# DLRM tower: feature transposes through TensorE taken in fp32, lookup jobs named by explicit tables, prologue table loads and stash evacuation reordered

A Trainium2 kernel in raw Bass, reviewed for correctness before it was run.

## The reference

~~~python
import numpy as np
import jax
import jax.numpy as jnp
def _softmax(x, axis=-1):
    return jax.nn.softmax(x, axis=axis)
def _gelu(x):
    return jax.nn.gelu(x, approximate=True)
def _silu(x):
    return jax.nn.silu(x)
def _sigmoid(x):
    return jax.nn.sigmoid(x)
def _layernorm(x, axis=-1, eps=1e-05):
    m = jnp.mean(x, axis=axis, keepdims=True)
    v = jnp.var(x, axis=axis, keepdims=True)
    return (x - m) / jnp.sqrt(v + eps)
def _scatter_add(tgt, idx, src, axis=0):
    return tgt.at[idx].add(src)
def _segment_sum(src, seg, n):
    return jax.ops.segment_sum(src, seg, n)
kernel_name = 'mk_dlrm_tower_d1_rec_r8_4f7285'
def setup_inputs(seed: int=0):
    np.random.seed(seed)
    _w = jnp.asarray
    def _rec_inputs():
        import jax
        import jax.numpy as jnp
        _tk = jax.random.key(seed)
        ids = jnp.stack([jax.random.randint(jax.random.fold_in(_tk, 200 + f), (2048,), 0, v, jnp.int32) for f, v in enumerate([1250, 125000, 1250, 1000, 1250, 1000, 1250, 1250, 1250, 1250, 1000, 1250, 1000, 12500, 1250, 1000, 1000, 1250, 1000, 12500, 12500, 1250, 1250, 12500, 12500, 12500])], axis=1)
        tbl_0 = 0.05 * jax.random.normal(jax.random.fold_in(_tk, 500 + 0), (1250, 128), jnp.float32)
        tbl_1 = 0.05 * jax.random.normal(jax.random.fold_in(_tk, 500 + 1), (125000, 128), jnp.float32)
        tbl_2 = 0.05 * jax.random.normal(jax.random.fold_in(_tk, 500 + 2), (1250, 128), jnp.float32)
        tbl_3 = 0.05 * jax.random.normal(jax.random.fold_in(_tk, 500 + 3), (1000, 128), jnp.float32)
        tbl_4 = 0.05 * jax.random.normal(jax.random.fold_in(_tk, 500 + 4), (1250, 128), jnp.float32)
        tbl_5 = 0.05 * jax.random.normal(jax.random.fold_in(_tk, 500 + 5), (1000, 128), jnp.float32)
        tbl_6 = 0.05 * jax.random.normal(jax.random.fold_in(_tk, 500 + 6), (1250, 128), jnp.float32)
        tbl_7 = 0.05 * jax.random.normal(jax.random.fold_in(_tk, 500 + 7), (1250, 128), jnp.float32)
        tbl_8 = 0.05 * jax.random.normal(jax.random.fold_in(_tk, 500 + 8), (1250, 128), jnp.float32)
        tbl_9 = 0.05 * jax.random.normal(jax.random.fold_in(_tk, 500 + 9), (1250, 128), jnp.float32)
        tbl_10 = 0.05 * jax.random.normal(jax.random.fold_in(_tk, 500 + 10), (1000, 128), jnp.float32)
        tbl_11 = 0.05 * jax.random.normal(jax.random.fold_in(_tk, 500 + 11), (1250, 128), jnp.float32)
        tbl_12 = 0.05 * jax.random.normal(jax.random.fold_in(_tk, 500 + 12), (1000, 128), jnp.float32)
        tbl_13 = 0.05 * jax.random.normal(jax.random.fold_in(_tk, 500 + 13), (12500, 128), jnp.float32)
        tbl_14 = 0.05 * jax.random.normal(jax.random.fold_in(_tk, 500 + 14), (1250, 128), jnp.float32)
        tbl_15 = 0.05 * jax.random.normal(jax.random.fold_in(_tk, 500 + 15), (1000, 128), jnp.float32)
        tbl_16 = 0.05 * jax.random.normal(jax.random.fold_in(_tk, 500 + 16), (1000, 128), jnp.float32)
        tbl_17 = 0.05 * jax.random.normal(jax.random.fold_in(_tk, 500 + 17), (1250, 128), jnp.float32)
        tbl_18 = 0.05 * jax.random.normal(jax.random.fold_in(_tk, 500 + 18), (1000, 128), jnp.float32)
        tbl_19 = 0.05 * jax.random.normal(jax.random.fold_in(_tk, 500 + 19), (12500, 128), jnp.float32)
        tbl_20 = 0.05 * jax.random.normal(jax.random.fold_in(_tk, 500 + 20), (12500, 128), jnp.float32)
        tbl_21 = 0.05 * jax.random.normal(jax.random.fold_in(_tk, 500 + 21), (1250, 128), jnp.float32)
        tbl_22 = 0.05 * jax.random.normal(jax.random.fold_in(_tk, 500 + 22), (1250, 128), jnp.float32)
        tbl_23 = 0.05 * jax.random.normal(jax.random.fold_in(_tk, 500 + 23), (12500, 128), jnp.float32)
        tbl_24 = 0.05 * jax.random.normal(jax.random.fold_in(_tk, 500 + 24), (12500, 128), jnp.float32)
        tbl_25 = 0.05 * jax.random.normal(jax.random.fold_in(_tk, 500 + 25), (12500, 128), jnp.float32)
        _rk = jax.random.fold_in(_tk, 7)
        r_dense_features = -0.000520686 + 1.00062 * jax.random.normal(jax.random.fold_in(_rk, 101), (2048, 128), jnp.float32)
        W_top1 = 0.0405887 * jax.random.normal(jax.random.fold_in(_tk, 801), (607, 512), jnp.float32)
        W_top2 = 0.0441942 * jax.random.normal(jax.random.fold_in(_tk, 802), (512, 256), jnp.float32)
        W_top3 = 0.0625 * jax.random.normal(jax.random.fold_in(_tk, 803), (256, 1), jnp.float32)
        b_top1 = jnp.zeros((512,), jnp.float32)
        b_top2 = jnp.zeros((256,), jnp.float32)
        return (r_dense_features, ids, tbl_0, tbl_1, tbl_2, tbl_3, tbl_4, tbl_5, tbl_6, tbl_7, tbl_8, tbl_9, tbl_10, tbl_11, tbl_12, tbl_13, tbl_14, tbl_15, tbl_16, tbl_17, tbl_18, tbl_19, tbl_20, tbl_21, tbl_22, tbl_23, tbl_24, tbl_25, W_top1, b_top1, W_top2, b_top2, W_top3)
    r_dense_features, ids, tbl_0, tbl_1, tbl_2, tbl_3, tbl_4, tbl_5, tbl_6, tbl_7, tbl_8, tbl_9, tbl_10, tbl_11, tbl_12, tbl_13, tbl_14, tbl_15, tbl_16, tbl_17, tbl_18, tbl_19, tbl_20, tbl_21, tbl_22, tbl_23, tbl_24, tbl_25, W_top1, b_top1, W_top2, b_top2, W_top3 = _rec_inputs()
    def _L0_rec_setup():
        import jax, jax.numpy as jnp
        import numpy as np
        F = 26
        N = F + 1
        _TRIU_I, _TRIU_J = np.triu_indices(N, k=1)
        key = jax.random.key(seed)
        k1, k2 = jax.random.split(key)
        B, D = (2048, 128)
        dense_features = jax.random.normal(k1, (B, D), dtype=jnp.float32)
        sparse_features = jax.random.normal(k2, (B, F, D), dtype=jnp.float32)
        return {'dense_features': dense_features, 'sparse_features': sparse_features}
    _L0_rec_all = _L0_rec_setup()
    _L0_rec_in = {k: v for k, v in _L0_rec_all.items() if k in ()}
    del _L0_rec_all
    return {'r_dense_features': r_dense_features, 'ids': ids, 'tbl_0': tbl_0, 'tbl_1': tbl_1, 'tbl_2': tbl_2, 'tbl_3': tbl_3, 'tbl_4': tbl_4, 'tbl_5': tbl_5, 'tbl_6': tbl_6, 'tbl_7': tbl_7, 'tbl_8': tbl_8, 'tbl_9': tbl_9, 'tbl_10': tbl_10, 'tbl_11': tbl_11, 'tbl_12': tbl_12, 'tbl_13': tbl_13, 'tbl_14': tbl_14, 'tbl_15': tbl_15, 'tbl_16': tbl_16, 'tbl_17': tbl_17, 'tbl_18': tbl_18, 'tbl_19': tbl_19, 'tbl_20': tbl_20, 'tbl_21': tbl_21, 'tbl_22': tbl_22, 'tbl_23': tbl_23, 'tbl_24': tbl_24, 'tbl_25': tbl_25, 'W_top1': W_top1, 'b_top1': b_top1, 'W_top2': W_top2, 'b_top2': b_top2, 'W_top3': W_top3}
def reference(r_dense_features, ids, tbl_0, tbl_1, tbl_2, tbl_3, tbl_4, tbl_5, tbl_6, tbl_7, tbl_8, tbl_9, tbl_10, tbl_11, tbl_12, tbl_13, tbl_14, tbl_15, tbl_16, tbl_17, tbl_18, tbl_19, tbl_20, tbl_21, tbl_22, tbl_23, tbl_24, tbl_25, W_top1, b_top1, W_top2, b_top2, W_top3):
    import jax
    import jax.numpy as jnp
    def _L0_rec_ref(dense_features, sparse_features):
        import jax, jax.numpy as jnp
        import numpy as np
        F = 26
        N = F + 1
        _TRIU_I, _TRIU_J = np.triu_indices(N, k=1)
        combined = jnp.concatenate([dense_features[:, None, :], sparse_features], axis=1)
        interactions = jnp.einsum('bnd,bmd->bnm', combined, combined)
        interactions_flat = interactions[:, _TRIU_I, _TRIU_J]
        return jnp.concatenate([dense_features, interactions_flat], axis=1)
    e = jnp.stack([tbl_0[ids[:, 0]], tbl_1[ids[:, 1]], tbl_2[ids[:, 2]], tbl_3[ids[:, 3]], tbl_4[ids[:, 4]], tbl_5[ids[:, 5]], tbl_6[ids[:, 6]], tbl_7[ids[:, 7]], tbl_8[ids[:, 8]], tbl_9[ids[:, 9]], tbl_10[ids[:, 10]], tbl_11[ids[:, 11]], tbl_12[ids[:, 12]], tbl_13[ids[:, 13]], tbl_14[ids[:, 14]], tbl_15[ids[:, 15]], tbl_16[ids[:, 16]], tbl_17[ids[:, 17]], tbl_18[ids[:, 18]], tbl_19[ids[:, 19]], tbl_20[ids[:, 20]], tbl_21[ids[:, 21]], tbl_22[ids[:, 22]], tbl_23[ids[:, 23]], tbl_24[ids[:, 24]], tbl_25[ids[:, 25]]], axis=1)
    z = _L0_rec_ref(r_dense_features, e)
    z = z.reshape(z.shape[0], -1)
    h = jnp.concatenate([z, r_dense_features], axis=1)
    h = jnp.maximum(h @ W_top1 + b_top1, 0.0)
    h = jnp.maximum(h @ W_top2 + b_top2, 0.0)
    y = h @ W_top3
    return y
_drawn_inputs = setup_inputs
def setup_inputs(seed=0):
    import zlib
    import numpy as np
    out = dict(_drawn_inputs(seed))
    spreads = {'b_top1': (0.0, 0.1), 'b_top2': (0.0, 0.1)}
    factors = {}
    for name, (base, spread) in spreads.items():
        noise = np.random.default_rng([zlib.crc32(name.encode()), seed]).standard_normal(out[name].shape)
        drawn = base * np.exp(spread * noise) if base else spread * noise
        out[name] = jnp.asarray(drawn.astype(out[name].dtype))
    for name, factor in factors.items():
        out[name] = (out[name] * factor).astype(out[name].dtype)
    return out
~~~

## The kernel before

This version passed the check below.

~~~python
import concourse.bass as bass
from concourse import mybir
from contextlib import ExitStack
P = 128
QUAD = 32
def dlrm_tower_kernel(nc, dense, ids, tables, W1, b1, W2, b2, W3, y):
    fp32, fp32r, fp16, i32 = mybir.dt.float32, mybir.dt.float32r, mybir.dt.float16, mybir.dt.int32
    bf16, u16 = mybir.dt.bfloat16, mybir.dt.uint16
    ALU = mybir.AluOpType
    ACT = mybir.ActivationFunctionType
    B, D = dense.shape
    F = len(tables)
    N = F + 1
    H1, H2 = W2.shape
    TILES = B // P
    PAIRS = TILES // 2
    PAIR_ROWS = N * (N - 1) // 2
    LANES = P // QUAD
    MQ = -(-(N - 1) // LANES)
    UNITS = 4
    UG = P // LANES // UNITS
    BANK = 512
    HC1, HC2 = H1 // P, H2 // P
    LOOKUP = (13, 16, 19, 4, 6, 11, 17)
    GROUPS = ((0, 1, 2, 3), (7, 8, 9, 10), (20, 21, 22, 23), (24, 25, 26, 5), (12, 15, 18, 14))
    NG, GROUP, NL = len(GROUPS), len(GROUPS[0]), len(LOOKUP)
    assert sorted(LOOKUP + sum(GROUPS, ())) == list(range(N)) and GROUPS[0][0] == 0
    ROWS = tables[LOOKUP[0] - 1].shape[0]
    assert all(tables[n - 1].shape[0] == ROWS for n in LOOKUP)
    LC = -(-ROWS // P)
    LP = ROWS // LC
    assert LP * LC == ROWS
    JOBS = [tuple(range(x, min(x + 2, NL))) for x in range(0, NL, 2)]
    NJ = len(JOBS)
    OHB = 4
    def runs(features):
        out, a = [], 0
        while a < len(features):
            e = a + 1
            step = features[e] - features[a] if e < len(features) else 1
            while e < len(features) and step > 0 and features[e] - features[e - 1] == step:
                e += 1
            out.append((a, features[a], features[e - 1] + 1, step if e > a + 1 else 1, e - a))
            a = e
        return out
    def columns(q):
        return min(MQ, N - 1 - MQ * q)
    def rows_of_chunk(mm):
        return QUAD * sum(mm < columns(q) for q in range(LANES))
    def pair_row(n, m):
        return D + n * (2 * N - n - 1) // 2 + (m - n - 1)
    pair_runs = []
    for n in range(N - 1):
        for q in range(LANES):
            lo = max(0, n - MQ * q)
            if lo < columns(q):
                pair_runs.append((n, lo, columns(q), q))
    def uses_of(jobs):
        first = [("T", 0, k) for k in range(NG)]
        second = [("T", 1, k) for k in range(NG)]
        if not jobs:
            return first + second
        return first + [("J", 0)] + second + [("J", g) for g in range(1, NJ)]
    PRO = [("J", g) for g in range(NJ)]
    STEADY = len(uses_of(True))
    assert len(PRO) % 2 == 0 and STEADY % 2 == 0
    ctx = ExitStack()
    with ctx:
        def sb(name, shape, dt=fp32):
            return ctx.enter_context(nc.sbuf_tensor(name, shape, dt))
        def pb(name, shape):
            return ctx.enter_context(nc.psum_tensor(name, shape, fp32))
        def sem(name):
            return ctx.enter_context(nc.semaphore(name))
        ident = sb("ident", [P, P])
        ident16 = sb("ident16", [P, P], fp16)
        identb = sb("identb", [P, P], bf16)
        w_dense = sb("w_dense", [D, H1])
        w_dense2 = sb("w_dense2", [D, H1])
        w_pair = sb("w_pair", [P, MQ, H1])
        w2_sb = sb("w2_sb", [P, HC1, H2])
        w3_sb = sb("w3_sb", [P, HC2])
        b1_sb = sb("b1_sb", [P, HC1])
        b2_sb = sb("b2_sb", [P, HC2])
        stage = sb("stage", [LP, 3, LC * D])
        tab_h = sb("tab_h", [LP, NL, LC, D])
        tab_l = sb("tab_l", [LP, NL, LC, D])
        row_i = sb("row_i", [LP, LC], i32)
        row = sb("row", [LP, LC])
        ids_all = sb("ids_all", [P, TILES, F], i32)
        ids16 = sb("ids16", [P, NL, TILES], fp16)
        onehot = sb("onehot", [LP, OHB, LC, 2 * P])
        stash = sb("stash", [D, NL, 2 * P])
        idx = sb("idx", [P, 2, F], i32)
        emb = sb("emb", [P, 2, NG, GROUP, D])
        featT = sb("featT", [D, 2, P, QUAD])
        denseT = sb("denseT", [D, 2, P])
        pairs = sb("pairs", [P, MQ, P])
        h1 = sb("h1", [P, HC1, P])
        h2 = sb("h2", [P, HC2, P])
        y_sb = sb("y_sb", [P, TILES])
        ps_t = pb("ps_t", [P, 2, BANK])
        ps_g = pb("ps_g", [P, 2, UG, P])
        ps_m = pb("ps_m", [P, BANK])
        ps_id = pb("ps_id", [P, 2, 2 * P])
        s_wd, s_wp, s_w2, s_ids = sem("s_wd"), sem("s_wp"), sem("s_w2"), sem("s_ids")
        s_stage = [sem(f"s_stage{x}") for x in range(3)]
        s_gather = [[sem(f"s_gather{b}_{k}") for k in range(NG)] for b in range(2)]
        s_idx = [sem(f"s_idx{b}") for b in range(2)]
        s_dense = [sem(f"s_dense{b}") for b in range(2)]
        s_open = sem("s_open")
        s_out = sem("s_out")
        s_zero, s_zero_feat, s_ident0, s_ident, s_ident16, s_row0, s_row, s_ids16, s_wsum = (
            sem(n) for n in ("s_zero", "s_zero_feat", "s_ident0", "s_ident", "s_ident16", "s_row0", "s_row",
                             "s_ids16", "s_wsum"))
        s_tab_h, s_tab_l = sem("s_tab_h"), sem("s_tab_l")
        s_tr, s_gram, s_p1, s_p2, s_py = (sem(n) for n in ("s_tr", "s_gram", "s_p1", "s_p2", "s_py"))
        s_id, s_looked = sem("s_id"), sem("s_looked")
        s_use_v, s_use_a, s_dt = sem("s_use_v"), sem("s_use_a"), sem("s_dt")
        s_onehot, s_placed = sem("s_onehot"), sem("s_placed")
        s_gram_v, s_gram_a = sem("s_gram_v"), sem("s_gram_a")
        s_h1, s_h2, s_y = sem("s_h1"), sem("s_h2"), sem("s_y")
        block = ctx.enter_context(nc.Block())
        dense_t = dense.rearrange("(p t) d -> t p d", t=TILES)
        ids_t = ids.rearrange("(p t) f -> t p f", t=TILES)
        def unit_move(u, j, q):
            c = columns(q)
            m0 = (N - 1) * j + MQ * q
            s0 = u * UG * LANES + j
            return (pairs[QUAD * q:QUAD * (q + 1), 0:c, s0:s0 + LANES * (UG - 1) + 1:LANES]
                    .rearrange("p m g -> p g m"),
                    ps_g[QUAD * j:QUAD * (j + 1), u % 2, :, m0:m0 + c])
        def group_moves(bank, b, k):
            words = featT[:, b].bitcast(u16).rearrange("p s (f h) -> p h f s", h=2)
            halves = ps_t[:, bank, :].bitcast(u16).rearrange("p (h f s) -> p h f s", h=2, s=P)
            return [(words[:, :, f0:end:step, :], halves[:, :, a:a + n, :])
                    for a, f0, end, step, n in runs(GROUPS[k])]
        def dense_move(bank, b):
            return (denseT[:, b, :].bitcast(u16).rearrange("p (s h) -> p h s", h=2),
                    ps_t[:, bank, :].bitcast(u16).rearrange("p (h f s) -> p h f s", h=2, s=P)[:, :, 0, :])
        def stash_moves(b):
            return [(featT[:, b, :, f0:end:step].rearrange("p s f -> p f s"),
                     stash[:, a:a + n, b * P:(b + 1) * P])
                    for a, f0, end, step, n in runs(LOOKUP)]
        def job_move(bank, g):
            n = len(JOBS[g])
            return (stash[:, JOBS[g][0]:JOBS[g][0] + n, :].rearrange("p x s -> p (x s)"),
                    ps_t[:, bank, 0:n * 2 * P])
        def all_pairs(eng, pair):
            pair(0, True, True)
            with eng.Fori(1, PAIRS - 1) as i:
                pair(i, False, True)
            pair(PAIRS - 1, False, False)
        def place(use, i, jobs):
            p = uses_of(jobs).index(use)
            return p % 2, len(PRO) // 2 + STEADY // 2 * i + p // 2
        def transposed(i, b, k):
            return (2 * i + b) * NG + k + 1
        def looked_up(g, r):
            return NL * r + JOBS[g][-1] + 1
        @block.sync
        def _(sp):
            def load_tile(i, b):
                sp.dma_start(idx[:, b, :], ids_t[2 * i + b]).then_inc(s_idx[b], 16)
                sp.dma_start(emb[:, b, 0, 0, :], dense_t[2 * i + b]).then_inc(s_dense[b], 16)
            def load_table(x):
                if x >= 3:
                    sp.wait_ge(s_tab_h, x - 2)
                    sp.wait_ge(s_tab_l, x - 2)
                sp.dma_start(stage[:, x % 3, :],
                             tables[LOOKUP[x] - 1].rearrange("(p c) d -> p (c d)", c=LC)).then_inc(s_stage[x % 3], 16)
            load_tile(0, 0)
            sp.dma_start(ids_all[:], ids.rearrange("(p t) f -> p t f", t=TILES)).then_inc(s_ids, 16)
            load_table(0)
            load_table(1)
            load_tile(0, 1)
            load_table(2)
            sp.dma_start(w_dense[:], W1[0:D, :]).then_inc(s_wd, 16)
            sp.dma_start(w_dense2[:], W1[D + PAIR_ROWS:D + PAIR_ROWS + D, :]).then_inc(s_wd, 16)
            sp.wait_ge(s_zero, 1)
            share = -(-len(pair_runs) // (NL - 3))
            for z, (n, lo, hi, q) in enumerate(pair_runs):
                r = pair_row(n, 1 + MQ * q + lo)
                part = QUAD * q + n
                sp.dma_start(w_pair[part:part + 1, lo:hi, :],
                             W1[r:r + hi - lo, :].rearrange("(a r) h -> a r h", a=1)).then_inc(s_wp, 16)
                if z % share == share // 2:
                    load_table(3 + z // share)
            sp.dma_start(w2_sb[:], W2.rearrange("(c p) n -> p c n", p=P)).then_inc(s_w2, 16)
            with nc.allow_non_contiguous_dma(reason="bias and last-layer vectors, 4 bytes a partition"):
                sp.dma_start(b1_sb[:], b1.rearrange("(c p) -> p c", p=P)).then_inc(s_w2, 16)
                sp.dma_start(b2_sb[:], b2.rearrange("(c p) -> p c", p=P)).then_inc(s_w2, 16)
                sp.dma_start(w3_sb[:], W3.rearrange("(c p) o -> p (c o)", p=P)).then_inc(s_w2, 16)
            def pair(i, jobs):
                for b in range(2):
                    sp.wait_ge(s_tr, transposed(i - 1, b, NG - 1))
                    load_tile(i, b)
            with sp.Fori(1, PAIRS) as i:
                pair(i, True)
            sp.wait_ge(s_y, TILES)
            sp.dma_start(y.rearrange("(p t) o -> p (t o)", t=TILES), y_sb[:]).then_inc(s_out, 16)
            sp.wait_ge(s_out, 16)
        @block.gpsimd
        def _(pool):
            pool.memset(ident[:], 0.0).then_inc(s_ident0, 1)
            pool.wait_ge(s_ident0, 1)
            pool.affine_select(out=ident[:], in_=ident[:], compare_op=ALU.not_equal, fill=1.0, base=0,
                               pattern=[[-1, P]], channel_multiplier=1).then_inc(s_ident, 1)
            pool.iota(row_i[:], pattern=[[1, LC]], base=0, channel_multiplier=LC).then_inc(s_row0, 1)
            pool.memset(w_pair[:], 0.0).then_inc(s_zero, 1)
            def tile(i, b):
                pool.wait_ge(s_idx[b], 16 * (i + 1))
                pool.sem_inc(s_open, 1)
                for k in range(NG):
                    for x, n in enumerate(GROUPS[k]):
                        if n:
                            pool.indirect_dma_start(
                                emb[:, b, k, x, :], None, tables[n - 1][:, :],
                                bass.IndirectOffsetOnAxis(ap=idx[:, b, n - 1:n], axis=0),
                            ).then_inc(s_gather[b][k], 16)
            for b in range(2):
                tile(0, b)
            with pool.Fori(1, PAIRS) as i:
                for b in range(2):
                    tile(i, b)
        @block.vector
        def _(dve):
            nc.vector.memset(featT[:, :, :, N:QUAD], 0.0).then_inc(s_zero_feat, 1)
            dve.wait_ge(s_row0, 1)
            nc.vector.tensor_copy(row[:], row_i[:]).then_inc(s_row, 1)
            dve.wait_ge(s_ident, 1)
            nc.vector.tensor_copy(ident16[:], ident[:]).then_inc(s_ident16, 1)
            nc.vector.tensor_copy(identb[:], ident[:]).then_inc(s_ident16, 1)
            dve.wait_ge(s_ids, 16)
            for x, n in enumerate(LOOKUP):
                nc.vector.tensor_copy(ids16[:, x, :], ids_all[:, :, n - 1]).then_inc(s_ids16, 1)
            dve.wait_ge(s_row, 1)
            def one_hots(x, r):
                dve.wait_ge(s_id, NJ * r + x // 2 + 1)
                before = NL * r + x - OHB + 1 if x >= OHB else NL * (r - 1) + (x + OHB if x + OHB < NL else x) + 1
                if x >= OHB or not (isinstance(r, int) and r == 0):
                    dve.wait_ge(s_looked, before)
                for c in range(LC):
                    last = nc.vector.tensor_scalar(onehot[:, x % OHB, c, :].bitcast(fp32r), ps_id[0:LP, x % 2, :],
                                                   row[:, c:c + 1], None, ALU.is_equal)
                last.then_inc(s_onehot, 1)
            def evacuate(use, i, jobs):
                bank, _ = place(use, i, jobs)
                if bank:
                    return
                if use[0] == "J":
                    dve.wait_ge(s_looked, looked_up(use[1], i + 1))
                    dve.wait_ge(s_placed, 2 * (i + 1))
                    nc.vector.tensor_copy(*job_move(0, use[1])).then_inc(s_use_v, 1)
                    return
                _, b, k = use
                dve.wait_ge(s_tr, transposed(i, b, k))
                if k == 0:
                    nc.vector.tensor_copy(*dense_move(0, b)).then_inc(s_dt, 1)
                for move in group_moves(0, b, k):
                    last = nc.vector.tensor_copy(*move)
                last.then_inc(s_use_v, 1)
            def gram(i, b, units):
                t = 2 * i + b
                for u in units:
                    dve.wait_ge(s_gram, t * UNITS + u + 1)
                    for j in (0, 1):
                        for q in range(LANES):
                            last = nc.vector.tensor_copy(*unit_move(u, j, q))
                    last.then_inc(s_gram_v, 1)
            for g in range(NJ):
                for x in JOBS[g]:
                    one_hots(x, 0)
                for x in JOBS[g]:
                    dve.wait_ge(s_stage[x % 3], 16 * (x // 3 + 1))
                    dve.wait_ge(s_tab_h, x + 1)
                    nc.vector.tensor_tensor(tab_l[:, x].rearrange("p c d -> p (c d)").bitcast(fp32r), stage[:, x % 3, :],
                                            tab_h[:, x].rearrange("p c d -> p (c d)"), ALU.subtract).then_inc(s_tab_l, 1)
                if g % 2:
                    dve.wait_ge(s_looked, looked_up(g - 1, 0))
                    nc.vector.tensor_copy(*job_move(0, g - 1)).then_inc(s_use_v, 1)
            dve.wait_ge(s_wd, 32)
            nc.vector.tensor_tensor(w_dense[:], w_dense[:], w_dense2[:], ALU.add).then_inc(s_wsum, 1)
            def evacuate_tile(i, b, jobs, x):
                for k in range(NG):
                    evacuate(("T", b, k), i, jobs)
                    if jobs and k in (0, 2):
                        one_hots(x + k // 2, i + 1)
            def pair(i, first, jobs):
                evacuate_tile(i, 0, jobs, 0)
                if jobs:
                    one_hots(2, i + 1)
                    evacuate(("J", 0), i, jobs)
                    one_hots(3, i + 1)
                gram(i, 0, range(UNITS))
                evacuate_tile(i, 1, jobs, 4)
                if jobs:
                    evacuate(("J", 1), i, jobs)
                    one_hots(6, i + 1)
                gram(i, 1, (0, 1))
                if jobs:
                    evacuate(("J", 2), i, jobs)
                gram(i, 1, (2, 3))
                if jobs:
                    evacuate(("J", 3), i, jobs)
            all_pairs(dve, pair)
        @block.scalar
        def _(act):
            for x in range(NL):
                act.wait_ge(s_stage[x % 3], 16 * (x // 3 + 1))
                nc.scalar.copy(tab_h[:, x].rearrange("p c d -> p (c d)").bitcast(fp32r),
                               stage[:, x % 3, :]).then_inc(s_tab_h, 1)
                if x % 4 == 3:
                    g = x // 2
                    act.wait_ge(s_looked, looked_up(g, 0))
                    nc.scalar.copy(*job_move(1, g)).then_inc(s_use_a, 1)
            if NL % 4 != 0:
                act.wait_ge(s_looked, looked_up(NJ - 1, 0))
                nc.scalar.copy(*job_move(1, NJ - 1)).then_inc(s_use_a, 1)
            act.wait_ge(s_w2, 64)
            def evacuate(use, i, jobs):
                bank, _ = place(use, i, jobs)
                if not bank:
                    return
                if use[0] == "J":
                    act.wait_ge(s_looked, looked_up(use[1], i + 1))
                    act.wait_ge(s_placed, 2 * (i + 1))
                    nc.scalar.copy(*job_move(1, use[1])).then_inc(s_use_a, 1)
                    return
                _, b, k = use
                act.wait_ge(s_tr, transposed(i, b, k))
                if k == 0:
                    nc.scalar.copy(*dense_move(1, b)).then_inc(s_dt, 1)
                for move in group_moves(1, b, k):
                    last = nc.scalar.copy(*move)
                last.then_inc(s_use_a, 1)
            def gram(i, b, units):
                t = 2 * i + b
                for u in units:
                    act.wait_ge(s_gram, t * UNITS + u + 1)
                    for j in (2, 3):
                        for q in range(LANES):
                            last = nc.scalar.copy(*unit_move(u, j, q))
                    last.then_inc(s_gram_a, 1)
            def relu1(t):
                act.wait_ge(s_p1, t + 1)
                for c in range(HC1):
                    last = nc.scalar.activation(h1[:, c, :], ps_m[:, c * P:(c + 1) * P], ACT.Relu,
                                                bias=b1_sb[:, c:c + 1])
                last.then_inc(s_h1, 1)
            def relu2(t):
                act.wait_ge(s_p2, t + 1)
                for c in range(HC2):
                    last = nc.scalar.activation(h2[:, c, :], ps_m[:, c * P:(c + 1) * P], ACT.Relu,
                                                bias=b2_sb[:, c:c + 1])
                last.then_inc(s_h2, 1)
            def take_y(t):
                act.wait_ge(s_py, t + 1)
                nc.scalar.copy(y_sb[:, bass.ds(t, 1)], ps_m[:, HC2 * P:HC2 * P + 1]).then_inc(s_y, 1)
            def pair(i, first, jobs):
                act.wait_ge(s_use_v, len(PRO) // 2 + STEADY // 2 * i)
                act.wait_ge(s_use_a, len(PRO) // 2 + STEADY // 2 * i)
                if not first:
                    act.wait_ge(s_gram, 2 * i * UNITS)
                evacuate(("T", 0, 0), i, jobs)
                evacuate(("T", 0, 1), i, jobs)
                for b in range(2):
                    for move in stash_moves(b):
                        last = nc.scalar.copy(*move)
                    last.then_inc(s_placed, 1)
                for k in range(2, NG):
                    evacuate(("T", 0, k), i, jobs)
                if not first:
                    relu1(2 * i - 1)
                    relu2(2 * i - 1)
                if jobs:
                    evacuate(("J", 0), i, jobs)
                if not first:
                    take_y(2 * i - 1)
                gram(i, 0, range(UNITS))
                for k in range(NG):
                    evacuate(("T", 1, k), i, jobs)
                relu1(2 * i)
                relu2(2 * i)
                if jobs:
                    evacuate(("J", 1), i, jobs)
                take_y(2 * i)
                gram(i, 1, (0, 1))
                if jobs:
                    evacuate(("J", 2), i, jobs)
                gram(i, 1, (2, 3))
                if jobs:
                    evacuate(("J", 3), i, jobs)
            all_pairs(act, pair)
            relu1(TILES - 1)
            relu2(TILES - 1)
            take_y(TILES - 1)
        @block.tensor
        def _(pe):
            pe.wait_ge(s_ident16, 2)
            pe.wait_ge(s_ids16, NL)
            def spread_ids(g, r):
                if g >= 1 or not (isinstance(r, int) and r == 0):
                    pe.wait_ge(s_onehot, NL * r + JOBS[g][0])
                for x in JOBS[g]:
                    for b in range(2):
                        last = nc.tensor.matmul(ps_id[:, x % 2, b * P:(b + 1) * P],
                                                ids16[:, x, bass.ds(2 * r + b, 1)].to_broadcast([P, P]),
                                                ident16[:], start=True, stop=True)
                last.then_inc(s_id, 1)
            def lookup(g, r, bank, freed, some=(0, 1)):
                if some[0] == 0 and not (isinstance(freed, int) and freed == 0):
                    pe.wait_ge(s_use_a if bank else s_use_v, freed)
                for x in JOBS[g][some[0]:some[-1] + 1]:
                    if isinstance(r, int) and r == 0:
                        pe.wait_ge(s_tab_h, x + 1)
                        pe.wait_ge(s_tab_l, x + 1)
                    pe.wait_ge(s_onehot, NL * r + x + 1)
                    out = ps_t[:, bank, x % 2 * 2 * P:(x % 2 + 1) * 2 * P]
                    for c in range(LC):
                        for part in (tab_h, tab_l):
                            last = nc.tensor.matmul(out, part[:, x, c, :].bitcast(fp32r),
                                                    onehot[:, x % OHB, c, :].bitcast(fp32r),
                                                    start=(c == 0 and part is tab_h),
                                                    stop=(c == LC - 1 and part is tab_l))
                    last.then_inc(s_looked, 1)
            def job(g, i, some=(0, 1)):
                bank, freed = place(("J", g), i, True)
                lookup(g, i + 1, bank, freed, some)
            def transposes(i, b, jobs, groups):
                for k in groups:
                    bank, freed = place(("T", b, k), i, jobs)
                    pe.wait_ge(s_use_a if bank else s_use_v, freed)
                    if k == 0:
                        pe.wait_ge(s_dense[b], 16 * (i + 1))
                    pe.wait_ge(s_gather[b][k], 16 * (GROUP - (k == 0)) * (i + 1))
                    for x in range(GROUP):
                        for h in range(2):
                            last = nc.tensor.transpose(ps_t[:, bank, :].bitcast(bf16)[:, (h * GROUP + x) * P:(h * GROUP + x + 1) * P],
                                                       emb[:, b, k, x, :].bitcast(bf16)[:, h::2], identb[:])
                    last.then_inc(s_tr, 1)
            def gram(i, b, units, jobs):
                t = 2 * i + b
                if units[0] == 0:
                    for k in (NG - 2, NG - 1):
                        bank, freed = place(("T", b, k), i, jobs)
                        pe.wait_ge(s_use_a if bank else s_use_v, freed + 1)
                    pe.wait_ge(s_placed, t + 1)
                    if isinstance(t, int) and t == 0:
                        pe.wait_ge(s_zero_feat, 1)
                for u in units:
                    if not isinstance(t, int) or t * UNITS + u >= 2:
                        pe.wait_ge(s_gram_v, t * UNITS + u - 1)
                        pe.wait_ge(s_gram_a, t * UNITS + u - 1)
                    for g in range(UG):
                        s0 = (u * UG + g) * LANES
                        last = nc.tensor.matmul(ps_g[:, u % 2, g, 0:LANES * (N - 1)],
                                                featT[:, b, s0:s0 + LANES, :],
                                                featT[:, b, s0:s0 + LANES, 1:N], start=True, stop=True)
                    last.then_inc(s_gram, 1)
            def layer1_ready(t):
                if isinstance(t, int) and t == 0:
                    pe.wait_ge(s_wsum, 1)
                    pe.wait_ge(s_wp, 16 * len(pair_runs))
                    pe.wait_ge(s_w2, 64)
                else:
                    pe.wait_ge(s_y, t)
                pe.wait_ge(s_dt, t + 1)
                pe.wait_ge(s_gram_v, (t + 1) * UNITS)
                pe.wait_ge(s_gram_a, (t + 1) * UNITS)
            def layer1(b, c):
                cols = slice(c * P, (c + 1) * P)
                nc.tensor.matmul(ps_m[:, cols], w_dense[:, cols], denseT[:, b, :], start=True, stop=False)
                for mm in range(MQ):
                    rows = rows_of_chunk(mm)
                    last = nc.tensor.matmul(ps_m[:, cols], w_pair[0:rows, mm, cols], pairs[0:rows, mm, :],
                                            start=False, stop=(mm == MQ - 1))
                if c == HC1 - 1:
                    last.then_inc(s_p1, 1)
            def layer1_and_transposes(t, i, b, jobs):
                transposes(i, b, jobs, (0, 1))
                layer1_ready(t)
                for c in range(HC1):
                    layer1(1 - b, c)
                    if c + 2 < NG:
                        transposes(i, b, jobs, (c + 2,))
            def layer2(t):
                pe.wait_ge(s_h1, t + 1)
                for c2 in range(HC2):
                    for c in range(HC1):
                        last = nc.tensor.matmul(ps_m[:, c2 * P:(c2 + 1) * P], w2_sb[:, c, c2 * P:(c2 + 1) * P],
                                                h1[:, c, :], start=(c == 0), stop=(c == HC1 - 1))
                last.then_inc(s_p2, 1)
            def layer3(t):
                pe.wait_ge(s_h2, t + 1)
                for c2 in range(HC2):
                    last = nc.tensor.matmul(ps_m[:, HC2 * P:HC2 * P + 1], h2[:, c2, :], w3_sb[:, c2:c2 + 1],
                                            start=(c2 == 0), stop=(c2 == HC2 - 1))
                last.then_inc(s_py, 1)
            spread_ids(0, 0)
            for g in range(NJ):
                if g + 1 < NJ:
                    spread_ids(g + 1, 0)
                lookup(g, 0, g % 2, g // 2)
            def pair(i, first, jobs):
                if jobs:
                    spread_ids(0, i + 1)
                if first:
                    transposes(i, 0, jobs, range(NG))
                else:
                    layer1_and_transposes(2 * i - 1, i, 0, jobs)
                if jobs:
                    job(0, i, (0,))
                    spread_ids(1, i + 1)
                if not first:
                    layer2(2 * i - 1)
                if jobs:
                    job(0, i, (1,))
                if not first:
                    layer3(2 * i - 1)
                gram(i, 0, range(UNITS), jobs)
                if jobs:
                    spread_ids(2, i + 1)
                layer1_and_transposes(2 * i, i, 1, jobs)
                if jobs:
                    job(1, i, (0,))
                    spread_ids(3, i + 1)
                layer2(2 * i)
                if jobs:
                    job(1, i, (1,))
                layer3(2 * i)
                gram(i, 1, (0, 1), jobs)
                if jobs:
                    job(2, i)
                gram(i, 1, (2, 3), jobs)
                if jobs:
                    job(3, i)
            all_pairs(pe, pair)
            layer1_ready(TILES - 1)
            for c in range(HC1):
                layer1(1, c)
            layer2(TILES - 1)
            layer3(TILES - 1)
_F = 26
_INS = (['r_dense_features', 'ids'] + [f'tbl_{f}' for f in range(_F)]
        + ['W_top1', 'b_top1', 'W_top2', 'b_top2', 'W_top3'])
def kernel(**inputs):
    import numpy as _np
    import concourse.bacc as _bacc
    from concourse import mybir as _mybir
    from concourse.bass_utils import run_bass_kernel_spmd as _run
    nc = _bacc.Bacc("TRN2", target_bir_lowering=False, num_devices=1)
    arrays, args = {}, []
    for name in _INS:
        a = _np.ascontiguousarray(inputs[name])
        arrays[f"in_{name}_dram"] = a
        args.append(nc.dram_tensor(f"in_{name}_dram", a.shape, _mybir.dt.from_np(a.dtype), kind="ExternalInput").ap())
    batch = inputs['r_dense_features'].shape[0]
    out = nc.dram_tensor("out_0_dram", (batch, 1), _mybir.dt.float32, kind="ExternalOutput").ap()
    dlrm_tower_kernel(nc, args[0], args[1], args[2:2 + _F], *args[2 + _F:], out)
    r = _run(nc, [arrays], core_ids=[0])
    return r.results[0]["out_0_dram"]
~~~

## The change

The version transposes each gathered embedding in one fp32 pass through TensorE against the fp32 identity. It drops the two bf16 half-word passes and the uint16 views that put the halves together again on the way out of PSUM. The pairing of one-hot lookups becomes an explicit `JOBS` list with `JOB_OF` and `SLOT` maps, so the grouping can be altered without touching index arithmetic. In the prologue all seven lookup tables are requested before the `w_pair` rows, and ScalarE splits tables 0 to 5 before it evacuates the first bank-1 job.

~~~diff
--- before.py
+++ after.py
@@ -4,9 +4,8 @@
 P = 128
 QUAD = 32
 def dlrm_tower_kernel(nc, dense, ids, tables, W1, b1, W2, b2, W3, y):
     fp32, fp32r, fp16, i32 = mybir.dt.float32, mybir.dt.float32r, mybir.dt.float16, mybir.dt.int32
-    bf16, u16 = mybir.dt.bfloat16, mybir.dt.uint16
     ALU = mybir.AluOpType
     ACT = mybir.ActivationFunctionType
     B, D = dense.shape
     F = len(tables)
@@ -29,9 +28,12 @@
     assert all(tables[n - 1].shape[0] == ROWS for n in LOOKUP)
     LC = -(-ROWS // P)
     LP = ROWS // LC
     assert LP * LC == ROWS
-    JOBS = [tuple(range(x, min(x + 2, NL))) for x in range(0, NL, 2)]
+    JOBS = [(0, 1), (2, 3), (4, 5), (6,)]
+    JOB_OF = {x: g for g, job in enumerate(JOBS) for x in job}
+    SLOT = {x: job.index(x) for job in JOBS for x in job}
+    assert sorted(JOB_OF) == list(range(NL))
     NJ = len(JOBS)
     OHB = 4
     def runs(features):
         out, a = [], 0
@@ -73,9 +75,8 @@
         def sem(name):
             return ctx.enter_context(nc.semaphore(name))
         ident = sb("ident", [P, P])
         ident16 = sb("ident16", [P, P], fp16)
-        identb = sb("identb", [P, P], bf16)
         w_dense = sb("w_dense", [D, H1])
         w_dense2 = sb("w_dense2", [D, H1])
         w_pair = sb("w_pair", [P, MQ, H1])
         w2_sb = sb("w2_sb", [P, HC1, H2])
@@ -130,15 +131,11 @@
             return (pairs[QUAD * q:QUAD * (q + 1), 0:c, s0:s0 + LANES * (UG - 1) + 1:LANES]
                     .rearrange("p m g -> p g m"),
                     ps_g[QUAD * j:QUAD * (j + 1), u % 2, :, m0:m0 + c])
         def group_moves(bank, b, k):
-            words = featT[:, b].bitcast(u16).rearrange("p s (f h) -> p h f s", h=2)
-            halves = ps_t[:, bank, :].bitcast(u16).rearrange("p (h f s) -> p h f s", h=2, s=P)
-            return [(words[:, :, f0:end:step, :], halves[:, :, a:a + n, :])
+            return [(featT[:, b, :, f0:end:step].rearrange("p s f -> p f s"),
+                     ps_t[:, bank, a * P:(a + n) * P].rearrange("p (f s) -> p f s", s=P))
                     for a, f0, end, step, n in runs(GROUPS[k])]
-        def dense_move(bank, b):
-            return (denseT[:, b, :].bitcast(u16).rearrange("p (s h) -> p h s", h=2),
-                    ps_t[:, bank, :].bitcast(u16).rearrange("p (h f s) -> p h f s", h=2, s=P)[:, :, 0, :])
         def stash_moves(b):
             return [(featT[:, b, :, f0:end:step].rearrange("p s f -> p f s"),
                      stash[:, a:a + n, b * P:(b + 1) * P])
                     for a, f0, end, step, n in runs(LOOKUP)]
@@ -176,17 +173,16 @@
             load_tile(0, 1)
             load_table(2)
             sp.dma_start(w_dense[:], W1[0:D, :]).then_inc(s_wd, 16)
             sp.dma_start(w_dense2[:], W1[D + PAIR_ROWS:D + PAIR_ROWS + D, :]).then_inc(s_wd, 16)
+            for x in range(3, NL):
+                load_table(x)
             sp.wait_ge(s_zero, 1)
-            share = -(-len(pair_runs) // (NL - 3))
-            for z, (n, lo, hi, q) in enumerate(pair_runs):
+            for n, lo, hi, q in pair_runs:
                 r = pair_row(n, 1 + MQ * q + lo)
                 part = QUAD * q + n
                 sp.dma_start(w_pair[part:part + 1, lo:hi, :],
                              W1[r:r + hi - lo, :].rearrange("(a r) h -> a r h", a=1)).then_inc(s_wp, 16)
-                if z % share == share // 2:
-                    load_table(3 + z // share)
             sp.dma_start(w2_sb[:], W2.rearrange("(c p) n -> p c n", p=P)).then_inc(s_w2, 16)
             with nc.allow_non_contiguous_dma(reason="bias and last-layer vectors, 4 bytes a partition"):
                 sp.dma_start(b1_sb[:], b1.rearrange("(c p) -> p c", p=P)).then_inc(s_w2, 16)
                 sp.dma_start(b2_sb[:], b2.rearrange("(c p) -> p c", p=P)).then_inc(s_w2, 16)
@@ -229,20 +225,19 @@
             dve.wait_ge(s_row0, 1)
             nc.vector.tensor_copy(row[:], row_i[:]).then_inc(s_row, 1)
             dve.wait_ge(s_ident, 1)
             nc.vector.tensor_copy(ident16[:], ident[:]).then_inc(s_ident16, 1)
-            nc.vector.tensor_copy(identb[:], ident[:]).then_inc(s_ident16, 1)
             dve.wait_ge(s_ids, 16)
             for x, n in enumerate(LOOKUP):
                 nc.vector.tensor_copy(ids16[:, x, :], ids_all[:, :, n - 1]).then_inc(s_ids16, 1)
             dve.wait_ge(s_row, 1)
             def one_hots(x, r):
-                dve.wait_ge(s_id, NJ * r + x // 2 + 1)
+                dve.wait_ge(s_id, NJ * r + JOB_OF[x] + 1)
                 before = NL * r + x - OHB + 1 if x >= OHB else NL * (r - 1) + (x + OHB if x + OHB < NL else x) + 1
                 if x >= OHB or not (isinstance(r, int) and r == 0):
                     dve.wait_ge(s_looked, before)
                 for c in range(LC):
-                    last = nc.vector.tensor_scalar(onehot[:, x % OHB, c, :].bitcast(fp32r), ps_id[0:LP, x % 2, :],
+                    last = nc.vector.tensor_scalar(onehot[:, x % OHB, c, :].bitcast(fp32r), ps_id[0:LP, SLOT[x], :],
                                                    row[:, c:c + 1], None, ALU.is_equal)
                 last.then_inc(s_onehot, 1)
             def evacuate(use, i, jobs):
                 bank, _ = place(use, i, jobs)
@@ -255,9 +250,9 @@
                     return
                 _, b, k = use
                 dve.wait_ge(s_tr, transposed(i, b, k))
                 if k == 0:
-                    nc.vector.tensor_copy(*dense_move(0, b)).then_inc(s_dt, 1)
+                    nc.vector.tensor_copy(denseT[:, b, :], ps_t[:, 0, 0:P]).then_inc(s_dt, 1)
                 for move in group_moves(0, b, k):
                     last = nc.vector.tensor_copy(*move)
                 last.then_inc(s_use_v, 1)
             def gram(i, b, units):
@@ -280,24 +275,26 @@
                     dve.wait_ge(s_looked, looked_up(g - 1, 0))
                     nc.vector.tensor_copy(*job_move(0, g - 1)).then_inc(s_use_v, 1)
             dve.wait_ge(s_wd, 32)
             nc.vector.tensor_tensor(w_dense[:], w_dense[:], w_dense2[:], ALU.add).then_inc(s_wsum, 1)
-            def evacuate_tile(i, b, jobs, x):
+            def evacuate_tile(i, b, jobs, g):
                 for k in range(NG):
                     evacuate(("T", b, k), i, jobs)
-                    if jobs and k in (0, 2):
-                        one_hots(x + k // 2, i + 1)
+                    if jobs and k % 2 == 0 and k // 2 < len(JOBS[g]):
+                        one_hots(JOBS[g][k // 2], i + 1)
             def pair(i, first, jobs):
                 evacuate_tile(i, 0, jobs, 0)
                 if jobs:
-                    one_hots(2, i + 1)
+                    one_hots(JOBS[1][0], i + 1)
                     evacuate(("J", 0), i, jobs)
-                    one_hots(3, i + 1)
+                    for x in JOBS[1][1:]:
+                        one_hots(x, i + 1)
                 gram(i, 0, range(UNITS))
-                evacuate_tile(i, 1, jobs, 4)
+                evacuate_tile(i, 1, jobs, 2)
                 if jobs:
                     evacuate(("J", 1), i, jobs)
-                    one_hots(6, i + 1)
+                    for x in JOBS[3]:
+                        one_hots(x, i + 1)
                 gram(i, 1, (0, 1))
                 if jobs:
                     evacuate(("J", 2), i, jobs)
                 gram(i, 1, (2, 3))
@@ -309,15 +306,13 @@
             for x in range(NL):
                 act.wait_ge(s_stage[x % 3], 16 * (x // 3 + 1))
                 nc.scalar.copy(tab_h[:, x].rearrange("p c d -> p (c d)").bitcast(fp32r),
                                stage[:, x % 3, :]).then_inc(s_tab_h, 1)
-                if x % 4 == 3:
-                    g = x // 2
-                    act.wait_ge(s_looked, looked_up(g, 0))
-                    nc.scalar.copy(*job_move(1, g)).then_inc(s_use_a, 1)
-            if NL % 4 != 0:
-                act.wait_ge(s_looked, looked_up(NJ - 1, 0))
-                nc.scalar.copy(*job_move(1, NJ - 1)).then_inc(s_use_a, 1)
+                if x == JOBS[2][-1]:
+                    act.wait_ge(s_looked, looked_up(1, 0))
+                    nc.scalar.copy(*job_move(1, 1)).then_inc(s_use_a, 1)
+            act.wait_ge(s_looked, looked_up(3, 0))
+            nc.scalar.copy(*job_move(1, 3)).then_inc(s_use_a, 1)
             act.wait_ge(s_w2, 64)
             def evacuate(use, i, jobs):
                 bank, _ = place(use, i, jobs)
                 if not bank:
@@ -329,9 +324,9 @@
                     return
                 _, b, k = use
                 act.wait_ge(s_tr, transposed(i, b, k))
                 if k == 0:
-                    nc.scalar.copy(*dense_move(1, b)).then_inc(s_dt, 1)
+                    nc.scalar.copy(denseT[:, b, :], ps_t[:, 1, 0:P]).then_inc(s_dt, 1)
                 for move in group_moves(1, b, k):
                     last = nc.scalar.copy(*move)
                 last.then_inc(s_use_a, 1)
             def gram(i, b, units):
@@ -396,16 +391,16 @@
             relu2(TILES - 1)
             take_y(TILES - 1)
         @block.tensor
         def _(pe):
-            pe.wait_ge(s_ident16, 2)
+            pe.wait_ge(s_ident16, 1)
             pe.wait_ge(s_ids16, NL)
             def spread_ids(g, r):
                 if g >= 1 or not (isinstance(r, int) and r == 0):
                     pe.wait_ge(s_onehot, NL * r + JOBS[g][0])
                 for x in JOBS[g]:
                     for b in range(2):
-                        last = nc.tensor.matmul(ps_id[:, x % 2, b * P:(b + 1) * P],
+                        last = nc.tensor.matmul(ps_id[:, SLOT[x], b * P:(b + 1) * P],
                                                 ids16[:, x, bass.ds(2 * r + b, 1)].to_broadcast([P, P]),
                                                 ident16[:], start=True, stop=True)
                 last.then_inc(s_id, 1)
             def lookup(g, r, bank, freed, some=(0, 1)):
@@ -415,9 +410,9 @@
                     if isinstance(r, int) and r == 0:
                         pe.wait_ge(s_tab_h, x + 1)
                         pe.wait_ge(s_tab_l, x + 1)
                     pe.wait_ge(s_onehot, NL * r + x + 1)
-                    out = ps_t[:, bank, x % 2 * 2 * P:(x % 2 + 1) * 2 * P]
+                    out = ps_t[:, bank, SLOT[x] * 2 * P:(SLOT[x] + 1) * 2 * P]
                     for c in range(LC):
                         for part in (tab_h, tab_l):
                             last = nc.tensor.matmul(out, part[:, x, c, :].bitcast(fp32r),
                                                     onehot[:, x % OHB, c, :].bitcast(fp32r),
@@ -434,11 +429,9 @@
                     if k == 0:
                         pe.wait_ge(s_dense[b], 16 * (i + 1))
                     pe.wait_ge(s_gather[b][k], 16 * (GROUP - (k == 0)) * (i + 1))
                     for x in range(GROUP):
-                        for h in range(2):
-                            last = nc.tensor.transpose(ps_t[:, bank, :].bitcast(bf16)[:, (h * GROUP + x) * P:(h * GROUP + x + 1) * P],
-                                                       emb[:, b, k, x, :].bitcast(bf16)[:, h::2], identb[:])
+                        last = nc.tensor.transpose(ps_t[:, bank, x * P:(x + 1) * P], emb[:, b, k, x, :], ident[:])
                     last.then_inc(s_tr, 1)
             def gram(i, b, units, jobs):
                 t = 2 * i + b
                 if units[0] == 0:
~~~

## The check

The check is the build for the chip, then a run in the instruction-level simulator with its race detector on. The run must end, and the outputs must be finite and agree with the reference within bounds. The ways it can end:

A. it passes
B. a data race: two accesses to the same memory (SBUF, PSUM or DRAM) that nothing orders, a PSUM bank conflict among them
C. a semaphore race: a wait that different increments can meet, or an increment or clear that is not ordered with a wait and can change what the wait sees
D. deadlock or hang: instructions wait on each other for ever, whether the build finds the cycle, the simulator stops, or the run times out
E. NaN or inf turns up in an output or on the way
F. wrong values: finite, but they differ from the reference by more than the check allows
G. a read of memory that was never written or still holds another tile's data, or an access out of bounds
H. the build refuses the kernel: no space, an operand or instruction that the hardware rules do not allow, or a check of the builder such as low-precision accumulation
I. the chip stops the program with an error

## The review, before the run

**Prologue order: the place that deserves the least trust.** SP now runs `for x in range(3, NL): load_table(x)` ahead of `s_zero` and all `w_pair` loads. `load_table(6)` needs `s_tab_h >= 4` and `s_tab_l >= 4`.
- `s_tab_l` 1 and 2 need only stages 0 and 1 and the one-hots of job 0. `s_tab_l` 3 needs stage 2.
- `s_tab_l` 4 needs load 3 (tab counts of 1) and one-hots 2 and 3. Those need `s_id >= 2`, and PE issues that spread after `s_onehot >= 2`.
- None of this waits for `w_pair`, `w2` or the biases, so SP always advances.
- `w_dense`, which DVE awaits with `s_wd` 32, is issued before these waits.

**ScalarE's moved evacuation.** ACT copies job 1 after `x == JOBS[2][-1]`, which is 5, instead of after 3.
- `tab_h` for 4 and 5 needs loads 4 and 5, which wait for tab counts of 2 and 3. Neither needs `s_use_a`.
- ACT then waits for `s_looked >= 4`. PE `lookup(1)` uses bank 1 with `freed` 0 and needs only tables 2 and 3.
- PE `lookup(2)` needs `s_use_v >= 1`, which DVE gives in its `g == 1` trip after `s_looked >= 2`.
- PE `lookup(3)` needs `s_use_a >= 1`, from the moved copy, and `s_tab_h >= 7`, which ACT produces after that copy. ACT's last wait is `s_looked >= 7`.
- There is no cycle. `s_use_a` and `s_use_v` both end the prologue at 2, equal to `len(PRO) // 2`.

**Stage buffers.** Each `s_stage` has one DMA in flight. Reload x waits until both readers of table x-3 have finished.

**Job maps.** `JOBS` lists the same four tuples as before, `SLOT[x]` equals `x % 2`, and `JOB_OF[x]` equals `x // 2`. In `evacuate_tile`, k = 0 and k = 2 give two one-hots, and k = 4 fails `k // 2 < len(JOBS[g])`. The one-hot order remains 0 to 6, so `s_onehot`, `s_looked` and `s_id` keep their counts. `ps_id` fills one bank, and `spread_ids` still waits until all earlier one-hots are taken.

**Identity.** PE now reads `ident`, written by Pool. DVE waits on `s_ident` before the `ident16` copy that raises `s_ident16`, and PE waits for 1. Only one increment remains, so the count is right and the order is transitive. `ident` is not written again.

**Transposes.** The output is `ps_t[:, bank, x * P:(x + 1) * P]`. Four times 128 fp32 fills exactly one 2 KiB bank. Input, identity and output are all fp32, and the Trainium skill's PSUM page says a transpose writes its input dtype uncast. Each transpose overwrites its own columns and nothing accumulates across them, so clearing written-bits over the bank is harmless. `s_tr` still rises once per group, so `transposed(i, b, k)` holds. The bank-free waits are unchanged.

**Evacuation layout.** `group_moves` pairs `featT[:, b, :, f0:end:step]` as p, f, s with slots a to a+n. `(24,25,26,5)` splits into runs of 3 and 1, and `(12,15,18,14)` into step 3 and a single. Slots follow the gather order in `emb[:, b, k, x, :]`. Dense is group 0, slot 0, so `ps_t[:, 0, 0:P]` is correct. In the final pair `("T", 1, 0)` has index 5 and bank 1, and ACT reads `ps_t[:, 1, 0:P]`.

**Reuse.** `denseT`, `featT`, `emb` and `idx` keep their earlier writers, readers and waits. The bytes written to `featT` are the same, and columns 27 to 31 are still zeroed first.

**Leftovers and numerics.** No use of `identb`, `u16`, `bf16`, `dense_move` or `share` remains. Less SBUF is used. The fp32 transpose loses nothing against the half-word form, and the fp32 products after it are unchanged.

Chances: A 93%, B 2%, C 1%, D 1%, E 0.5%, F 1%, G 0.5%, H 1%, I 0%.

Forecast: A

## The result

The version passed the check.

## Why

The pass shows that the run ends, that the race detector finds nothing, and that the values agree. The reasons below are read from the code.

**Moved bank-1 evacuation.** ScalarE splits tables 0 to 5. At `if x == JOBS[2][-1]:` it then waits for `looked_up(1, 0)`, which is 4.
- That count needs lookups of tables 0 to 3. They need `s_tab_h` and `s_tab_l` up to 4 and one-hots 0 to 3, none of which waits for `s_use_a`.
- Tables 4 and 5 reach `stage` after tab counts of 2 and 3, so ScalarE gets to the wait.
- In the prologue only PE's `lookup(3, 0, 1, 1)` needs `s_use_a >= 1`. ScalarE's own wait for `looked_up(3, 0)`, which is 7, stands after the copy that raises it.

Had the test been `x == 2`, ScalarE would have waited for `s_looked >= 4` before its own copy of table 3. PE needs that copy for the fourth lookup, so both would wait for ever. Setting the copy of job 1 behind the wait for 7 would also close a cycle.

**Table loads ahead of `w_pair`.** SP now blocks inside `load_table(3)` to `load_table(6)`. The largest need is tab counts of 4, met by loads 0 to 3 and one-hots 0 to 3. No prologue step on ScalarE, DVE or PE waits for `s_wp`. `s_w2` is awaited by ScalarE after its prologue copies and by PE in `layer1_ready`.

**Stage reuse.** Load x overwrites the slot of table x-3, which ScalarE and DVE both read. `load_table` waits for `s_tab_h` and `s_tab_l` at x-2, so both have finished. With the `s_tab_l` wait dropped, the DMA could overwrite `stage` while DVE subtracts.

**Identity.** `identb` is gone, so `s_ident16` rises once, and the wait became `pe.wait_ge(s_ident16, 1)`. Left at 2, PE would never start. Pool writes `ident`, DVE waits on `s_ident` before the copy that raises `s_ident16`, and that order covers PE's direct read of `ident`.

**Transpose layout.** Four fp32 transposes of 128 columns take 2048 bytes, exactly one bank. Writer and reader changed together: `ps_t[:, bank, x * P:(x + 1) * P]` against `(f s)` slots in `group_moves`, and columns 0 to P for `denseT` on both engines. In the last pair there are no jobs, so `("T", 1, 0)` has index 5 and bank 1. ScalarE therefore makes that dense copy and needs the new form too. A reader left on the split-half view would have taken wrong bytes.

**Buffer release.** `s_tr` still rises once per group, on the last of four transposes instead of eight. The Trainium skill's TensorE page says matmuls complete in program order, so that one increment covers the group. SP's waits on `s_tr` before `load_tile` keep their numbers.

**Job maps.** `JOBS` holds the same four tuples as the old expression, and `JOB_OF` and `SLOT` equal `x // 2` and `x % 2`. The one-hots still come in order 0 to 6, so the counts of `s_onehot`, `s_id` and `s_looked` are unchanged.

**Not settled.** The check compares within bounds, so it does not show that the fp32 transpose returns every bit unchanged. No timing is shown. The slips named above were not run.

## On a chip

The simulator pass leaves open whether a chip's fp32 transpose carries every bit of the gathered rows, and how long the new order takes; nothing shown measures either. The Trainium skill's PSUM page says a transpose writes its input dtype uncast, which supports the layout but is not a run of this kernel.

## The review in hindsight

The forecast was right. The step that decided it was the prologue walk with numbers: ScalarE's wait for `s_looked >= 4` needs only tables 0 to 3, and PE's first need of `s_use_a` comes in `lookup(3)`, behind the moved copy. Counting the single increment left on `s_ident16` against the new wait closed the other likely hang.

It also checked the last pair, where `("T", 1, 0)` falls to bank 1 and ScalarE makes the dense copy. A check of the steady trips alone would have missed that path.

Two statements went further than their support: "The bytes written to `featT` are the same" and "The fp32 transpose loses nothing against the half-word form". The layout argument shows that each element lands in the same place. The old form moved 16-bit halves and the new one moves fp32 values, and neither the code nor a comparison within bounds proves the bits identical.

## What to carry to other kernels

When an evacuation moves within an engine's stream, list what its wait needs and check that the same engine does not produce any of it later; then find the first place where another engine needs the result. When a producer instruction is removed, recount its semaphore against every wait. When a PSUM layout changes, follow each reader on each engine, including the last trip, where the bank parity may differ.
